# A change to a kernel

A Trainium2 kernel in raw Bass. Each change is traced through the code before it is run; then its result is given, and at the end why.

## The inputs

The reference program's inputs, by name, type and shape:

~~~text
L0_attn_x: float32 [16, 512, 128]
L0_attn_w_q: float32 [128, 128]
L0_attn_w_k: float32 [128, 32]
L0_attn_w_v: float32 [128, 32]
L0_attn_w_o: float32 [128, 128]
L0_ffn_Wr: float32 [8, 128]
L0_ffn_br: float32 [8]
L0_ffn_W1: float32 [8, 512, 128]
L0_ffn_b1: float32 [8, 512]
L0_ffn_W2: float32 [8, 128, 512]
L0_ffn_b2: float32 [8, 128]
L0_ffn_gamma: float32 [128]
L0_ffn_beta: float32 [128]
~~~

## The kernel

This version passes the check below. Parts that the changes do not touch are left out, as marked.

~~~python
import numpy as np
import concourse.bass as bass
from concourse import mybir
from contextlib import ExitStack
BATCH, SEQ, D = 16, 512, 128
HEADS, KV, HD = 16, 4, 8
REP = HEADS // KV
E, F = 8, 512
P = 128
T = SEQ // P
FC = F // P
QK = (HEADS + KV) * HD
QKV = QK + KV * HD
CAP, EPS, THETA = 50.0, 1e-5, 10000.0
TERMS = 8
ROWS = TERMS * HD
SLOT = 1024
MASKS = 5
DW = D + 2
SLOTS = 5
TILES = BATCH * T
PICKS = 2
HALVES = 2
HB = BATCH // HALVES
HT = HB * T
NT = HT * PICKS + E - 1
NSLOT = HALVES * NT
LAG, H_LAG = 4, 2
STEPS = BATCH * KV
X_RING, O_RING = 9, 4
LEAD = X_RING // 2
W_RING, B_RING = 4, 8
X_LOADS = 4
PICK_RING = 3
W_LOADS = 10
MISC_RING = 2
T_RING = 3
ZERO_ROWS, ZERO_DMAS = 9, 8
assert ZERO_ROWS * ZERO_DMAS >= NT
NEWTON = 11
FIRST_SLOT_STEP, LAST_SLOT_STEP = 12, 55
FIRST_SCATTER, SCATTERS_A_STEP = (3, 19), (8, 6)
COMBINE_AT = {36 + 2 * c: c for c in range(HB)} | {56 + c: HB + c for c in range(HB)}
GROUPS = [range(0, 4), range(4, 8), range(8, 12), range(12, 14), range(14, 16)]
FINISH = {43: [0], 44: [1], 45: [2], 46: [3], 51: [4], 52: [5], 53: [6], 54: [7], 60: [8], 61: [9], 62: [10, 11], 63: [12, 13]}
def opening():
# ... lines 47 to 50 left out
    for k, part in enumerate(rms):
# ... lines 52 to 56 left out
        if k + 2 < HB:
            out += [("x_norm", k + 2)]
    return out + [("k_transpose", 0, 0), ("k_transpose", 0, 1)] + [("q_transpose", 0, t) for t in range(T)]
def router_extras():
    at = {n: [] for n in range(STEPS + KV)}
# ... lines 62 to 73 left out
    at[18] += [("count", 1), ("total", 1), ("rank", 1)]
    return at
def attention_step(b, g):
    def s(k):
        return ("scores", b, g, k)
    return ((("normalise_x", b + 1), s(0), s(1), "slot", ("y_transpose", b - 1, 2), s(2), "slot", ("exp", b, 0, 0),
             ("x_transpose", b + 1), s(3), ("pv", b - 1, 3, 0), "slot", s(4), ("pv", b - 1, 3, 1), "slot", ("exp", b, 0, 1),
             ("qkv", b + 1, 0), ("qkv", b + 1, 1), "slot"),
# ... lines 82 to 90 left out
def make_order():
    out, extras = opening(), router_extras()
    slots_done, scattered = 0, [0, 0]
    for n in range(STEPS + KV):
        b, g = n // KV, n % KV
        step = list(attention_step(b, g))
        span = LAST_SLOT_STEP - FIRST_SLOT_STEP
        want = (NSLOT + LAG) * min(max(n + 1 - FIRST_SLOT_STEP, 0), span) // span
        count = want - slots_done
        places = [i for i, part in enumerate(step) if part == "slot"]
# ... lines 101 to 104 left out
        step = [part for part in step if part != "slot"]
        if not count:
            for u, k in ((0, 1), (1, 4)):
                step.remove(("exp", b, g, u))
# ... lines 109 to 127 left out
        for part in step:
            if part[0] in ATTENTION and not 0 <= part[1] < BATCH:
                continue
            out.append(part)
    assert slots_done == NSLOT + LAG and scattered == [HT * PICKS] * 2
    out += [("finish", c) for c in GROUPS[-1]]
    assert len(set(out)) == len(out)
    return out
ATTENTION = ("normalise_x", "scores", "y_transpose", "exp", "x_transpose", "pv", "qkv", "qk_rms", "y_tok", "split", "out_proj",
             "k_transpose", "q_transpose")
MISC = ("y_transpose", "y_tok", "out_proj", "x_transpose", "qkv", "k_transpose", "q_transpose", "slot", "router_transpose", "router",
        "count", "total", "rank")
ORDER = make_order()
USE = {part: n for n, part in enumerate(part for part in ORDER if part[0] in MISC)}
def diag_slots():
    place = {}
    for pair in range(2):
        first, second = (0, 1) if pair == 0 else (3, 4)
        for a in range(2):
            h = 2 * pair + a
            place[h, 0] = first * SLOT + 512 * a
            place[h, 3] = second * SLOT + 512 * a
            place[h, 1] = second * SLOT + 512 * a + 128
            place[h, 2] = 2 * SLOT + 512 * a + 256 * pair
    return place
PLACE = diag_slots()
def build_program(nc, x, w_q, w_k, w_v, w_o, b1t, w1t, w2t, wrt, br, b2, gamma, beta, rope, out):
# ... lines 155 to 157 left out
    ALU = mybir.AluOpType
    ACT = mybir.ActivationFunctionType
    X = mybir.AxisListType.X
    ctx = ExitStack()
    with ctx:
        def sb(name, shape, dt=f32):
            return ctx.enter_context(nc.sbuf_tensor(name, shape, dt))
        def sem(name):
            return ctx.enter_context(nc.semaphore(name))
        rows_in = [nc.dram_tensor(f"rows_in{h}", [ZERO_DMAS * ZERO_ROWS * P, DW], f32).ap() for h in range(HALVES)]
        rows_out = [nc.dram_tensor(f"rows_out{h}", [PICKS * (HT * P + ZERO_ROWS * P), D], f32).ap() for h in range(HALVES)]
# ... lines 169 to 176 left out
        br_sb = sb("br_sb", [P, E])
        b1_t = [sb(f"b1_t{i}", [P, FC]) for i in range(B_RING)]
        b2_t = [sb(f"b2_t{i}", [P, D]) for i in range(W_RING)]
        gb = sb("gb", [P, 2, D])
# ... lines 181 to 184 left out
        before = sb("before", [P, P], bf16)
# ... lines 186 to 214 left out
        slot_i = sb("slot_i", [P, PICKS, TILES], i32)
        tile_e = sb("tile_e", [P, NSLOT], i32)
        tile_rev = sb("tile_rev", [P, NSLOT])
        xsT = [sb(f"xsT{i}", [P, P]) for i in range(T_RING)]
        hT = [sb(f"hT{i}", [P, F]) for i in range(T_RING)]
        o_row = [sb(f"o_row{i}", [P, D]) for i in range(O_RING)]
        o_idx = [sb(f"o_idx{i}", [P, 1], i32) for i in range(O_RING)]
        xs = [sb(f"xs{i}", [P, DW]) for i in range(X_RING)]
        space = sb("space", [P, 3456])
        def cuts(of=space):
            at = [0]
            def cut(n, dt=f32):
                v = of[:, at[0]:at[0] + n]
                at[0] += n
                assert at[0] <= of.shape[1], at[0]
                return v if dt == f32 else v.bitcast(dt)
            return cut
        cut = cuts()
        lg = cut(HT * E).rearrange("p (t e) -> p t e", e=E)
        both = cut(2 * HT * E)
        lg2 = both[:, 0:HT * E].rearrange("p (t e) -> p t e", e=E)
        r_tmp = both[:, HT * E:2 * HT * E].rearrange("p (t e) -> p t e", e=E)
        rank = both.rearrange("p (e c) -> p e c", e=E)
        oh_b = cut(PICKS * HT * E // 2, bf16).rearrange("p (e c) -> p e c", e=E)
        tot_b = cut(E * P // 2, bf16).rearrange("p (e c) -> p e c", e=E)
        cmp = cut((E - 1) * NT).rearrange("p (e n) -> p e n", e=E - 1)
        tile_f = cut(NT)
        m12 = cut(PICKS * HT).rearrange("p (j t) -> p j t", j=PICKS)
        r_idx = cut(HT)
        gap = cut(HT)
        gap_e = cut(HT)
        slot_f = cut(PICKS * HT).rearrange("p (j t) -> p j t", j=PICKS)
        nt, inc1, inc2, start = (cut(E) for _ in range(4))
        cnt_i = cut(E, i32)
        rxT = [cut(T * P) for _ in range(2)]
        cut = cuts()
        picked = [cut(T * PICKS * D).rearrange("p (t j d) -> p t j d", t=T, j=PICKS) for _ in range(PICK_RING)]
        c_mv = cut(TILES * 2).rearrange("p (t k) -> p t k", k=2)
        c_ve, c_rstd, c_tmp = (cut(TILES) for _ in range(3))
        zero_rows = probs[1][:, 0:ZERO_ROWS * DW]
        ps_score = [ctx.enter_context(nc.psum_tensor(f"ps_score{i}", [P, SLOT], f32)) for i in range(2)]
        ps_y = ctx.enter_context(nc.psum_tensor("ps_y", [P, SEQ], f32))
        ps_hid = ctx.enter_context(nc.psum_tensor("ps_hid", [P, F], f32))
        ps_misc = [ctx.enter_context(nc.psum_tensor(f"ps_misc{i}", [P, 512], f32)) for i in range(MISC_RING)]
        x_loaded = [sem(f"x_loaded{i}") for i in range(X_LOADS)]
        w_loaded, consts_made = sem("w_loaded"), sem("consts_made")
        zeroed, zero_made = [sem(f"zeroed{i}") for i in range(HALVES)], sem("zero_made")
        stat_done, aggr_done, ln_chain = sem("stat_done"), sem("aggr_done"), sem("ln_chain")
        shift_ready, act_xn, dve_xn, router_xn = sem("shift_ready"), sem("act_xn"), sem("dve_xn"), sem("router_xn")
        route, gap_ready, gap_exp, slots_ready = sem("route"), sem("gap_ready"), sem("gap_exp"), sem("slots_ready")
        onehot_ready, tot_ready = sem("onehot_ready"), sem("tot_ready")
        scattered = [sem(f"scattered{i}") for i in range(HALVES)]
        tile_e_ready = sem("tile_e_ready")
        xn_ready = sem("xn_ready")
        misc_full, misc_free = sem("misc_full"), [sem(f"misc_free{i}") for i in range(MISC_RING)]
        qk_ready, sq_ready = sem("qk_ready"), sem("sq_ready")
        ms_ready, rms_chain = sem("ms_ready"), sem("rms_chain")
        qkn_ready, rope_ready, rope_step = sem("qkn_ready"), sem("rope_ready"), sem("rope_step")
        rows_ready, split_ready = sem("rows_ready"), sem("split_ready")
        kq_ready, beta_added = sem("kq_ready"), sem("beta_added")
        score_full, score_free = sem("score_full"), sem("score_free")
        exp_done, mask_done = sem("exp_done"), sem("mask_done")
        pv_done, y_free = sem("pv_done"), sem("y_free")
        den_ready = sem("den_ready")
        xs_loaded = [sem(f"xs_loaded{i}") for i in range(X_RING)]
        w1_loaded = [sem(f"w1_loaded{i}") for i in range(W_RING)]
        w2_loaded = [sem(f"w2_loaded{i}") for i in range(W_RING)]
        hid_full, hid_free = sem("hid_full"), sem("hid_free")
        o_ready = sem("o_ready")
        o_stored = [sem(f"o_stored{i}") for i in range(O_RING)]
        picked_in = [sem(f"picked_in{i}") for i in range(PICK_RING)]
        ids_made = sem("ids_made")
        parted, summed, c_stats, c_mv_ready = sem("parted"), sem("summed"), sem("c_stats"), sem("c_mv_ready")
        c_chain = sem("c_chain")
        fin_chain, combined = sem("fin_chain"), sem("combined")
        out_stored = sem("out_stored")
        def fill(pe, part):
            n = USE[part]
            if n >= MISC_RING:
                pe.wait_ge(misc_free[n % MISC_RING], n // MISC_RING)
            return ps_misc[n % MISC_RING]
        def drain(eng, part):
            n = USE[part]
            eng.wait_ge(misc_full, n + 1)
            return ps_misc[n % MISC_RING], misc_free[n % MISC_RING]
        def freed(part):
            n = USE[part]
            return misc_free[n % MISC_RING], n // MISC_RING + 1
        roots = [part for part in ORDER if part[0] == "root"]
        def root_done(c):
            k = [r[1] <= c < r[2] for r in roots].index(True)
            return (k + 1) * (NEWTON + 1)
        def finished(c):
            return [part[1] for part in ORDER if part[0] == "finish"].index(c) + 1
        block = ctx.enter_context(nc.Block())
        @block.sync
        def _(sp):
            def weights(pairs):
                for dst, src in pairs:
                    sp.dma_start(dst, src).then_inc(w_loaded, 16)
            for b in range(BATCH):
                q = b % X_LOADS
                if b >= X_LOADS:
                    sp.wait_ge(x_loaded[q], 16 * (b // X_LOADS))
                sp.dma_start(x_res[:, b * T * D:(b + 1) * T * D].rearrange("p (t d) -> p t d", t=T),
                             x[b].rearrange("(t p) d -> p t d", p=P)).then_inc(x_loaded[q], 16)
                if b == 0:
                    weights(((w_qkv[:, 0:HEADS * HD], w_q), (w_qkv[:, HEADS * HD:QK], w_k), (w_qkv[:, QK:QKV], w_v)))
                elif b == X_LOADS - 1:
                    weights(((wr_sb[:, :], wrt), (br_sb[:, :], br.rearrange("(o e) -> o e", o=1).broadcast_to([P, E])),
                             (cos2[:, :, :], rope[0].rearrange("(t p) d -> p t d", p=P)),
                             (sin2[:, :, :], rope[1].rearrange("(t p) d -> p t d", p=P)), (w_out[:, :], w_o),
                             (gb[:, 0, :], gamma.rearrange("(o e) -> o e", o=1).broadcast_to([P, D])),
                             (gb[:, 1, :], beta.rearrange("(o e) -> o e", o=1).broadcast_to([P, D]))))
            sp.wait_ge(zero_made, 2)
            span = P * ZERO_ROWS
            for h in range(HALVES):
                for n in range(ZERO_DMAS):
                    sp.dma_start(rows_in[h][n * span:(n + 1) * span, :].rearrange("(p r) d -> p (r d)", r=ZERO_ROWS),
                                 zero_rows).then_inc(zeroed[h], 16)
            def load_rows(n):
                if n % NT == 0:
                    sp.wait_ge(scattered[n // NT], 16 * HT * PICKS)
                sp.dma_start(xs[n % X_RING][:, :], rows_in[n // NT][n % NT * P:(n % NT + 1) * P, :]).then_inc(xs_loaded[n % X_RING], 16)
            def load_w1(n):
                if n % NT == 0:
                    sp.wait_ge(tile_e_ready, 2 * (n // NT + 1))
                if n >= W_RING:
                    sp.wait_ge(hid_full, n - W_RING + 1)
                e = sp.value_load(tile_e[0:1, n:n + 1], min_val=0, max_val=E - 1)
                sp.dma_start(w1_t[n % W_RING][:, :], w1t[:, bass.ds(e * F, F)]).then_inc(w1_loaded[n % W_RING], 16)
                sp.dma_start(b1_t[n % B_RING][:, :], b1t[:, bass.ds(e * FC, FC)]).then_inc(w1_loaded[n % W_RING], 16)
            def load_w2(n):
                e = sp.value_load(tile_e[0:1, n:n + 1], min_val=0, max_val=E - 1)
                sp.dma_start(w2_t[n % W_RING][:, :].rearrange("p (k d) -> p k d", d=D),
                             w2t[:, bass.ds(e * FC, FC), :]).then_inc(w2_loaded[n % W_RING], 16)
                sp.dma_start(b2_t[n % W_RING][:, :], b2[bass.ds(e, 1), :].broadcast_to([P, D])).then_inc(w2_loaded[n % W_RING], 16)
            def slot(s):
                if s == 0:
                    for n in range(LEAD):
                        load_rows(n)
                    load_w1(0)
                if s + LEAD < NSLOT:
                    load_rows(s + LEAD)
                if s + 1 < NSLOT:
                    load_w1(s + 1)
                m = s - LAG
                if m >= 0:
                    sp.wait_ge(o_ready, m + 1)
                if s < NSLOT:
                    load_w2(s)
            def picks(c):
                if c % HB == 0:
                    done = NT * (c // HB + 1)
                    for k in range(O_RING):
                        sp.wait_ge(o_stored[k], 16 * len(range(k, done, O_RING)))
                if c >= PICK_RING:
                    sp.wait_ge(summed, c - PICK_RING + 1)
                rows = PICKS * T * P
                sp.dma_start(picked[c % PICK_RING],
                             rows_out[c // HB][c % HB * rows:(c % HB + 1) * rows, :].rearrange("(t p j) d -> p t j d", p=P, j=PICKS))\
                    .then_inc(picked_in[c % PICK_RING], 16)
            def finish(c):
                sp.wait_ge(combined, finished(c))
                sp.dma_start(out[c].rearrange("(t p) d -> p t d", p=P),
                             u[:, c % HB * T:(c % HB + 1) * T, :]).then_inc(out_stored, 16)
# ... lines 381 to 427 left out
            def scatter(h, n):
                if n == 0:
                    pool.wait_ge(slots_ready, h + 1)
                    pool.wait_ge(zeroed[h], 16 * ZERO_DMAS)
                    pool.wait_ge(router_xn, h + 1)
                    pool.wait_ge(ids_made, 1)
                t, j = h * HT + n // PICKS, n % PICKS
                pool.indirect_dma_start(rows_in[h], bass.IndirectOffsetOnAxis(ap=slot_i[:, j, t:t + 1], axis=0),
                                        xn_half[:, t % HT, :], None).then_inc(scattered[h], 16)
            def slot(s):
                m = s - LAG
                if m >= 0:
                    pool.wait_ge(o_ready, m + 1)
                    pool.indirect_dma_start(rows_out[m // NT], bass.IndirectOffsetOnAxis(ap=o_idx[m % O_RING][:, :], axis=0),
                                            o_row[m % O_RING][:, :], None).then_inc(o_stored[m % O_RING], 16)
            for part, *a in ORDER:
                if part == "exp":
                    mask(*a)
                elif part == "scatter":
                    scatter(*a)
                elif part == "slot":
                    slot(*a)
        @block.scalar
        def _(act):
            def tanh(b, g, k):
                n = b * 4 + g
                if n == 1 and k == 0:
                    for h in range(HALVES):
                        act.wait_ge(zeroed[h], 16 * ZERO_DMAS)
                act.wait_ge(score_full, n * SLOTS + (k + 1))
                if k == 0 and n >= 2:
                    act.wait_ge(pv_done, n - 1)
                nc.scalar.activation(probs[g % 2][:, k * SLOT:(k + 1) * SLOT], ps_score[(SLOTS * g + k) % 2][:, :],
                                     ACT.Tanh, scale=1.0 / (CAP * HD ** 0.5)).then_inc(score_free, 1)
            def exp(b, g, unit):
                k0, k1 = ((0, 2), (2, SLOTS))[unit]
                act.wait_ge(score_free, (b * 4 + g) * SLOTS + k1)
                v = probs[g % 2][:, k0 * SLOT:k1 * SLOT]
                nc.scalar.activation(v, v, ACT.Exp, scale=CAP).then_inc(exp_done, 1)
            def x_norm(c):
                act.wait_ge(shift_ready, [c < r[2] for r in roots].index(True) + 1)
                for t in range(c * T, (c + 1) * T):
                    last = nc.scalar.activation(xn_half[:, t, 0:D], x_res[:, t * D:(t + 1) * D], ACT.Identity,
                                                scale=rstd[:, t:t + 1], bias=shift[:, t:t + 1])
                last.then_inc(act_xn, 1)
            def take_router(part):
                bank, free = drain(act, part)
                nc.scalar.activation(rxT[part[1] % 2], bank[:, :], ACT.Copy).then_inc(free, 1)
            def gap_exponent(h):
                act.wait_ge(gap_ready, h + 1)
                nc.scalar.activation(gap_e, gap, ACT.Exp).then_inc(gap_exp, 1)
            def hidden(s):
                m = s - H_LAG
                if not 0 <= m < NSLOT:
                    return
                act.wait_ge(hid_full, m + 1)
                for c in range(FC):
                    last = nc.scalar.activation(hT[m % T_RING][:, c * P:(c + 1) * P], ps_hid[:, c * P:(c + 1) * P],
                                                ACT.Relu, bias=b1_t[m % B_RING][:, c:c + 1])
                last.then_inc(hid_free, 1)
            for item in ORDER:
                part, *a = item
                if part == "scores":
                    tanh(*a)
                elif part == "exp":
                    exp(*a)
                elif part == "x_norm":
                    if a[0] < HB:
                        x_norm(*a)
                elif part == "router_transpose":
                    if a[0] < HB:
                        take_router(item)
                elif part == "count":
                    gap_exponent(*a)
                elif part == "slot":
                    hidden(*a)
        @block.tensor
        def _(pe):
            pe.wait_ge(consts_made, 12)
            def scores(b, g, k):
                par, n = b % 2, (b * 4 + g) * SLOTS + k
                if g == 0 and k == 0:
                    pe.wait_ge(kq_ready, b + 1)
                if n >= 2:
                    pe.wait_ge(score_free, n - 1)
                dst = ps_score[n % 2]
                for (h, i), at in sorted(PLACE.items(), key=lambda it: (it[1] % 512, it[1])):
                    if at // SLOT != k:
                        continue
                    head = REP * g + h
                    at -= k * SLOT
                    cols = SEQ - P * i
                    rows = slice(ROWS * (head % 2), ROWS * (head % 2) + ROWS)
                    last = nc.tensor.matmul(dst[:, at:at + cols], kT[par][rows, (g - head % 2) % KV, i * P:(i + 1) * P],
                                            qT[par][rows, head // 2, i * P:SEQ], start=(at % 512 == 0), stop=True,
                                            skip_group_check=True)
                last.then_inc(score_full, 1)
            def pv(b, g, half):
                n = b * 4 + g
                if half == 0:
                    pe.wait_ge(mask_done, n * MASKS + MASKS)
                    if n >= 1:
                        pe.wait_ge(y_free, n)
                for i in (0,) if half == 0 else range(1, T):
                    for h in range(REP):
                        at = PLACE[h, i]
                        last = nc.tensor.matmul(ps_y[32 * h:32 * h + 32, i * P:SEQ], v_aug[b % 2][:, i, g, :],
# ... lines 535 to 538 left out
            def four_transposes(bank, part):
                for t in range(T):
                    last = nc.tensor.transpose(bank[:, t * P:(t + 1) * P], part(t), ident[:, :])
                last.then_inc(misc_full, 1)
            def y_transpose(item):
                _, b, g = item
                pe.wait_ge(y_free, b * 4 + (g + 1))
                four_transposes(fill(pe, item), lambda t: y_raw[g % 2][:, t * P:(t + 1) * P])
            def y_tok_transpose(item):
                pe.wait_ge(*freed(("y_transpose", item[1], KV - 1)))
                four_transposes(fill(pe, item), lambda t: y_tok[:, t, :])
            def out_proj(item):
                pe.wait_ge(*freed(("y_tok", item[1])))
                bank = fill(pe, item)
                for t in range(T):
                    last = nc.tensor.matmul(bank[:, t * P:(t + 1) * P], yT[:, t * P:(t + 1) * P], w_out[:, :],
                                            start=(t == 0), stop=True, skip_group_check=True)
                last.then_inc(misc_full, 1)
            def x_transpose(item):
                pe.wait_ge(xn_ready, item[1] * T + T)
                four_transposes(fill(pe, item), lambda t: xn[:, t, :])
            def qkv(item):
                _, b, half = item
                if b == 0:
                    pe.wait_ge(w_loaded, 16 * W_LOADS)
                pe.wait_ge(*freed(("x_transpose", b)))
                bank = fill(pe, item)
                for v in range(2):
                    t = 2 * half + v
                    last = nc.tensor.matmul(bank[:, v * QKV:(v + 1) * QKV], xnT[:, t * P:(t + 1) * P], w_qkv[:, :],
                                            start=(v == 0), stop=True, skip_group_check=True)
                last.then_inc(misc_full, 1)
            def k_transpose(item):
                _, b, which = item
                pe.wait_ge(rows_ready, b * 9 + 9)
                bank = fill(pe, item)[:, :].bitcast(bf16)
                for v in range(2):
                    for t in range(T):
                        at, pair = (v * T + t) * P, 2 * which + v
                        last = nc.tensor.transpose(bank[:, at:at + P],
                                                   k_rows[:, t, pair:pair + 2, :, :].rearrange("p v r d -> p (v r d)"),
                                                   ident_b[:, :])
                last.then_inc(misc_full, 1)
            def q_transpose(item):
                t = item[2]
                bank = fill(pe, item)[:, :].bitcast(bf16)
                for j in range(HEADS // 2):
                    last = nc.tensor.transpose(bank[:, j * P:(j + 1) * P],
                                               q_rows[:, t, 2 * j:2 * j + 2, :, :].rearrange("p h r d -> p (h r d)"),
                                               ident_b[:, :])
                last.then_inc(misc_full, 1)
            def router_transpose(item):
                c = item[1]
                if c < HB:
                    pe.wait_ge(act_xn, c + 1)
                else:
                    pe.wait_ge(dve_xn, (c - HB + 1) * T)
                four_transposes(fill(pe, item), lambda t: xn_half[:, (c * T + t) % HT, 0:D])
            def router(item):
                c = item[1]
                pe.wait_ge(*freed(("router_transpose", c)))
                bank = fill(pe, item)
                for t in range(T):
                    last = nc.tensor.matmul(bank[:, t * E:(t + 1) * E], rxT[c % 2][:, t * P:(t + 1) * P], wr_sb[:, :],
                                            start=(t == 0), stop=True, skip_group_check=True)
                last.then_inc(misc_full, 1)
            def count(item):
                pe.wait_ge(onehot_ready, PICKS * (item[1] + 1))
                bank = fill(pe, item)
                for e in range(E):
                    last = nc.tensor.matmul(bank[0:PICKS * HT, e:e + 1], oh_b[:, e, :], ones_b[:, :], start=(e == 0), stop=True,
                                            skip_group_check=True)
                last.then_inc(misc_full, 1)
            def total(item):
                pe.wait_ge(*freed(("count", item[1])))
                bank = fill(pe, item)
                for e in range(E):
                    last = nc.tensor.matmul(bank[:, e:e + 1], tot_b[0:PICKS * HT, e, :], ones_b[0:PICKS * HT, :], start=(e == 0), stop=True,
                                            skip_group_check=True)
                last.then_inc(misc_full, 1)
            def rank_rows(item):
                bank = fill(pe, item)
                c = PICKS * HT
                nc.tensor.matmul(bank[:, :].rearrange("p (e c) -> p e c", e=E), before[:, :], oh_b[:, :, :],
                                 start=True, stop=False, skip_group_check=True)
                for e in range(E):
                    last = nc.tensor.matmul(bank[:, e * c:(e + 1) * c], tot_b[0:c, e, :], before[0:c, 0:c],
                                            start=False, stop=True, skip_group_check=True)
                last.then_inc(misc_full, 1)
            def slot(item):
                s = item[1]
                bank = fill(pe, item)
                if s < NSLOT:
                    pe.wait_ge(xs_loaded[s % X_RING], 16 * (s // X_RING + 1))
                    last = nc.tensor.transpose(bank[:, 0:P], xs[s % X_RING][:, 0:D], ident[:, :])
                m = s - LAG
                if m >= 0:
                    pe.wait_ge(w2_loaded[m % W_RING], 32 * (m // W_RING + 1))
                    pe.wait_ge(hid_free, m + 1)
                    for c in range(FC):
                        last = nc.tensor.matmul(bank[:, P:2 * P], hT[m % T_RING][:, c * P:(c + 1) * P],
                                                w2_t[m % W_RING][:, c * P:(c + 1) * P], start=(c == 0 and s >= NSLOT),
                                                stop=(c == FC - 1), skip_group_check=True)
                last.then_inc(misc_full, 1)
                m = s - H_LAG
                if 0 <= m < NSLOT:
                    pe.wait_ge(w1_loaded[m % W_RING], 32 * (m // W_RING + 1))
                    pe.wait_ge(*freed(("slot", m)))
                    if m >= 1:
                        pe.wait_ge(hid_free, m)
                    for c in range(FC):
                        last = nc.tensor.matmul(ps_hid[:, c * P:(c + 1) * P], w1_t[m % W_RING][:, c * P:(c + 1) * P],
                                                xsT[m % T_RING][:, :], start=(c == 0), stop=True, skip_group_check=True)
                    last.then_inc(hid_full, 1)
            for item in ORDER:
                part, *a = item
                if part == "scores":
                    scores(*a)
                elif part == "pv":
                    pv(*a)
                elif part == "y_transpose":
                    y_transpose(item)
                elif part == "y_tok":
                    y_tok_transpose(item)
                elif part == "out_proj":
                    out_proj(item)
                elif part == "x_transpose":
                    x_transpose(item)
                elif part == "qkv":
                    qkv(item)
                elif part == "k_transpose":
                    k_transpose(item)
                elif part == "q_transpose":
                    q_transpose(item)
                elif part == "router_transpose":
                    router_transpose(item)
                elif part == "router":
                    router(item)
                elif part == "count":
                    count(item)
                elif part == "total":
                    total(item)
                elif part == "rank":
                    rank_rows(item)
                elif part == "slot":
                    slot(item)
        @block.vector
        def _(dve):
            V = nc.vector
            V.memset(zero_rows, 0.0).then_inc(zero_made, 1)
            def newton(sem_, base, a, y, tmp, parts=(0, 1)):
                def step(n):
                    for k, ins in enumerate((lambda: V.tensor_tensor(tmp, y, y, ALU.mult),
                                             lambda: V.scalar_tensor_tensor(tmp, tmp, -0.5, a, ALU.mult, ALU.mult),
                                             lambda: V.scalar_tensor_tensor(y, tmp, 1.5, y, ALU.add, ALU.mult))):
                        dve.wait_ge(sem_, base + 3 * n + k + 2)
                        ins().then_inc(sem_, 1)
                if 0 in parts:
                    V.tensor_scalar(tmp.bitcast(i32), a.bitcast(i32), 1, None, ALU.logical_shift_right).then_inc(sem_, 1)
                    dve.wait_ge(sem_, base + 1)
                    V.tensor_scalar(y.bitcast(i32), tmp.bitcast(i32), -1.0, float(0x5f3759df), ALU.mult, ALU.add).then_inc(sem_, 1)
                    step(0)
                if 1 in parts:
                    step(1)
                    step(2)
            def row_stats(b):
                dve.wait_ge(x_loaded[b % X_LOADS], 16 * (b // X_LOADS + 1))
                for t in range(T):
                    V.bn_stats(stats[b % 2][:, t, :], x_res[:, (b * T + t) * D:(b * T + t + 1) * D]).then_inc(stat_done, 1)
                dve.wait_ge(stat_done, b * T + T)
                for t in range(T):
                    V.bn_aggr(mv[:, b * T + t, :], stats[b % 2][:, t, :]).then_inc(aggr_done, 1)
            def row_root(item):
                _, b0, b1 = item
                base = roots.index(item) * (NEWTON + 1)
                v = slice(b0 * T, b1 * T)
                dve.wait_ge(aggr_done, b1 * T)
                V.tensor_scalar(ve[:, v], mv[:, v, 1], EPS, None, ALU.add).then_inc(ln_chain, 1)
                dve.wait_ge(ln_chain, base + 1)
                newton(ln_chain, base + 1, ve[:, v], rstd[:, v], nr_tmp[:, v])
                if b1 <= HB:
                    dve.wait_ge(ln_chain, base + 1 + NEWTON)
                    V.scalar_tensor_tensor(shift[:, v], mv[:, v, 0], -1.0, rstd[:, v], ALU.mult, ALU.mult).then_inc(shift_ready, 1)
            def x_norm(c):
                if c == HB:
                    dve.wait_ge(scattered[0], 16 * HT * PICKS)
                dve.wait_ge(ln_chain, root_done(c))
                for t in range(c * T, (c + 1) * T):
                    V.tensor_scalar(xn_half[:, t - HT, 0:D], x_res[:, t * D:(t + 1) * D], mv[:, t:t + 1, 0], rstd[:, t:t + 1],
                                    ALU.subtract, ALU.mult).then_inc(dve_xn, 1)
            def normalise(b):
                dve.wait_ge(ln_chain, root_done(b))
                for t in range(T):
                    V.tensor_scalar(xn[:, t, :], x_res[:, (b * T + t) * D:(b * T + t + 1) * D],
                                    mv[:, b * T + t:b * T + t + 1, 0], rstd[:, b * T + t:b * T + t + 1],
                                    ALU.subtract, ALU.mult).then_inc(xn_ready, 1)
            def take(item, dst):
                bank, free = drain(dve, item)
                V.tensor_copy(dst, bank[:, :]).then_inc(free, 1)
            def take_qkv(item):
                _, b, half = item
                if b == 0:
                    dve.wait_ge(consts_made, 12)
                    dve.wait_ge(w_loaded, 16 * W_LOADS)
                bank, free = drain(dve, item)
                bank = bank[:, 0:2 * QKV].rearrange("p (u c) -> p u c", u=2)
                V.tensor_copy(qk[:, 2 * half:2 * half + 2, :, :].rearrange("p u h d -> p u (h d)"),
                              bank[:, :, 0:QK]).then_inc(qk_ready, 1)
                V.tensor_copy(v_aug[b % 2][:, 2 * half:2 * half + 2, :, 0:HD],
                              bank[:, :, QK:QKV].rearrange("p u (g d) -> p u g d", g=KV)).then_inc(free, 1)
            def qk_square(b):
                dve.wait_ge(qk_ready, 2 * b + 2)
                V.tensor_tensor(qk_a[:, :, :, :], qk[:, :, :, :], qk[:, :, :, :], ALU.mult).then_inc(sq_ready, 1)
                dve.wait_ge(sq_ready, b + 1)
                V.tensor_reduce(ms[:, :], qk_a[:, :, :, :].rearrange("p t h d -> p (t h) d"), X, ALU.add).then_inc(ms_ready, 1)
                dve.wait_ge(ms_ready, 2 * b + 1)
                V.tensor_scalar(ms[:, :], ms[:, :], 1.0 / HD, EPS, ALU.mult, ALU.add).then_inc(ms_ready, 1)
            def qk_root(b, parts):
                dve.wait_ge(ms_ready, 2 * b + 2)
                newton(rms_chain, b * NEWTON, ms[:, :], rms[:, :], rms_tmp[:, :], parts)
            by_head = [P, T, HEADS + KV, HD]
            def qk_scale(b):
                dve.wait_ge(rms_chain, b * NEWTON + NEWTON)
                v = qk[:, :, :, :].rearrange("p t h d -> p (t h) d")
                V.tensor_tensor(v, v, rms[:, :].unsqueeze(2).broadcast_to([P, T * (HEADS + KV), HD]), ALU.mult).then_inc(qkn_ready, 1)
                dve.wait_ge(qkn_ready, b + 1)
                V.tensor_tensor(qk_a[:, :, :, :], qk[:, :, :, :], cos2[:, :, :].unsqueeze(2).broadcast_to(by_head),
                                ALU.mult).then_inc(rope_step, 1)
            def qk_rotate(b):
                for half in range(2):
                    o, s = HD // 2 * half, HD // 2 * (1 - half)
                    V.tensor_tensor(qk_b[:, :, :, o:o + HD // 2], qk[:, :, :, s:s + HD // 2],
                                    sin2[:, :, o:o + HD // 2].unsqueeze(2).broadcast_to([P, T, HEADS + KV, HD // 2]),
                                    ALU.mult).then_inc(rope_step, 1)
                dve.wait_ge(rope_step, 3 * b + 3)
                V.tensor_tensor(qk_a[:, :, :, :], qk_a[:, :, :, :], qk_b[:, :, :, :], ALU.add).then_inc(rope_ready, 1)
            qk_rms = (qk_square, lambda b: qk_root(b, (0,)), lambda b: qk_root(b, (1,)), qk_scale, qk_rotate)
            def split_first(b):
                dve.wait_ge(rope_ready, b + 1)
                V.tensor_copy(parts[0][:, :, :, :], qk_a[:, :, :, :]).then_inc(split_ready, 1)
                dve.wait_ge(split_ready, 4 * b + 1)
                V.tensor_tensor(qk_b[:, :, :, :], qk_a[:, :, :, :], parts[0][:, :, :, :], ALU.subtract).then_inc(split_ready, 1)
            def split_rest(b):
                dve.wait_ge(split_ready, 4 * b + 2)
                V.tensor_copy(parts[1][:, :, :, :], qk_b[:, :, :, :]).then_inc(split_ready, 1)
                dve.wait_ge(split_ready, 4 * b + 3)
                V.tensor_tensor(parts[2][:, :, :, :], qk_b[:, :, :, :], parts[1][:, :, :, :], ALU.subtract).then_inc(split_ready, 1)
# ... lines 786 to 798 left out
            def take_k(item):
                _, b, which = item
                bank, free = drain(dve, item)
                V.tensor_copy(kT[b % 2][:, 2 * which:2 * which + 2, :],
                              bank[:, :].bitcast(bf16).rearrange("p (u c) -> p u c", u=2)).then_inc(free, 1)
            def take_q(item):
                _, b, t = item
                bank, free = drain(dve, item)
                V.tensor_copy(qT[b % 2][:, :, t * P:(t + 1) * P],
                              bank[:, :].bitcast(bf16).rearrange("p (j c) -> p j c", c=P)).then_inc(free, 1)
                if t == T - 1:
                    for back in range(2):
                        dve.wait_ge(*freed(("q_transpose", b, t - back)))
                    dve.sem_inc(kq_ready, 1)
            def take_y(b, g):
                dve.wait_ge(pv_done, b * 4 + (g + 1))
                V.tensor_copy(y_raw[g % 2][:, :], ps_y[:, :]).then_inc(y_free, 1)
# ... lines 816 to 826 left out
            def add_out(item):
                b = item[1]
                bank, free = drain(dve, item)
                v = x_res[:, b * T * D:(b + 1) * T * D]
                V.tensor_tensor(v, v, bank[:, :], ALU.add).then_inc(free, 1)
                dve.wait_ge(*freed(item))
                v = v.rearrange("p (t d) -> p t d", t=T)
                V.tensor_tensor(v, v, gb[:, 1, :].unsqueeze(1).broadcast_to([P, T, D]), ALU.add).then_inc(beta_added, 1)
            steps = [0]
            def link(ins):
                ins.then_inc(route, 1)
                steps[0] += 1
                dve.wait_ge(route, steps[0])
            by_e = [P, HT, E]
            rev = rev_e[:, :].unsqueeze(1).broadcast_to(by_e)
            def take_logits(item):
                c = item[1]
                bank, free = drain(dve, item)
                t = c % HB * T
                V.tensor_tensor(lg[:, t:t + T, :], bank[:, 0:T * E].rearrange("p (t e) -> p t e", e=E),
                                br_sb[:, :].unsqueeze(1).broadcast_to([P, T, E]), ALU.add).then_inc(free, 1)
            def top(h):
                for back in range(2):
# ... lines 850 to 853 left out
                for j in range(PICKS):
                    link(V.tensor_reduce(m12[:, j, :], logits, X, ALU.max))
                    link(V.tensor_tensor(r_tmp, logits, m12[:, j, :].unsqueeze(2).broadcast_to(by_e), ALU.is_equal))
                    link(V.tensor_tensor(r_tmp, r_tmp, rev, ALU.mult))
                    link(V.tensor_reduce(r_idx, r_tmp, X, ALU.max))
                    link(V.tensor_tensor(r_tmp, rev, r_idx.unsqueeze(2).broadcast_to(by_e), ALU.is_equal))
                    V.tensor_copy(oh_b[:, :, j * HT:(j + 1) * HT], r_tmp.rearrange("p t e -> p e t")).then_inc(onehot_ready, 1)
                    if j == 0:
                        V.tensor_copy(xn_half[:, :, D + 1], r_idx).then_inc(router_xn, 1)
                        link(V.scalar_tensor_tensor(lg2.rearrange("p t e -> p (t e)"), r_tmp.rearrange("p t e -> p (t e)"),
                                                    -1e30, lg.rearrange("p t e -> p (t e)"), ALU.mult, ALU.add))
                        logits = lg2
                V.tensor_tensor(gap, m12[:, 1, :], m12[:, 0, :], ALU.subtract).then_inc(gap_ready, 1)
            def spread_count(item):
                n = PICKS * HT
                bank, free = drain(dve, item)
                V.tensor_copy(tot_b[0:n], bank[0:n, 0:E].unsqueeze(2).broadcast_to([n, E, P])).then_inc(free, 1)
            incl = inc2
            def starts(item):
                bank, free = drain(dve, item)
                V.tensor_scalar(cnt_i, bank[:, 0:E], float(P - 1), None, ALU.add).then_inc(free, 1)
                dve.wait_ge(*freed(item))
                link(V.tensor_scalar(cnt_i, cnt_i, 7, None, ALU.logical_shift_right))
                link(V.tensor_copy(nt, cnt_i))
                a, b_ = nt, inc2
                for sh in (1, 2, 4):
                    link(V.tensor_copy(b_[:, 0:sh], a[:, 0:sh]))
                    link(V.tensor_tensor(b_[:, sh:E], a[:, sh:E], a[:, 0:E - sh], ALU.add))
                    a, b_ = b_, (inc2 if b_ is inc1 else inc1)
                assert a is incl
                link(V.tensor_tensor(start, incl, nt, ALU.subtract))
                link(V.tensor_scalar(start, start, float(P), None, ALU.mult))
            def place_rows(item):
                h = item[1]
                bank, free = drain(dve, item)
                v = slice(h * HT, (h + 1) * HT)
                V.tensor_tensor(rank, bank[:, :].rearrange("p (e c) -> p e c", e=E),
                                start.unsqueeze(2).broadcast_to([P, E, PICKS * HT]), ALU.add).then_inc(free, 1)
                dve.wait_ge(*freed(item))
                link(V.tensor_tensor(rank, rank, oh_b, ALU.mult))
                link(V.tensor_reduce(slot_f.rearrange("p j t -> p (j t)"), rank.rearrange("p e c -> p c e"), X, ALU.add))
                V.tensor_copy(slot_i[:, :, v], slot_f).then_inc(slots_ready, 1)
                n = slice(h * NT, (h + 1) * NT)
                link(V.tensor_tensor(cmp, slot_nr[:, :].unsqueeze(1).broadcast_to([P, E - 1, NT]),
                                     incl[:, 0:E - 1].unsqueeze(2).broadcast_to([P, E - 1, NT]), ALU.is_ge))
                link(V.tensor_reduce(tile_f, cmp.rearrange("p e n -> p n e"), X, ALU.add))
                V.tensor_scalar(tile_rev[:, n], tile_f, -1.0, float(E), ALU.mult, ALU.add).then_inc(tile_e_ready, 1)
                V.tensor_copy(tile_e[:, n], tile_f).then_inc(tile_e_ready, 1)
                dve.wait_ge(gap_exp, h + 1)
                link(V.tensor_scalar(weight[:, v], gap_e, 1.0, None, ALU.add))
                link(V.reciprocal(weight[:, v], weight[:, v]))
            def slot(item):
                s = item[1]
                m = s - LAG
                bank, free = drain(dve, item)
                if s < NSLOT:
                    last = V.tensor_copy(xsT[s % T_RING][:, :], bank[:, 0:P])
                if m >= 0:
                    if m >= O_RING:
                        dve.wait_ge(o_stored[m % O_RING], 16 * (m // O_RING))
                    V.scalar_tensor_tensor(o_idx[m % O_RING][:, :], xs[m % X_RING][:, D + 1:D + 2], tile_rev[:, m:m + 1],
                                           xs[m % X_RING][:, D:D + 1], ALU.not_equal, ALU.add)
                    last = V.tensor_tensor(o_row[m % O_RING][:, :], bank[:, P:2 * P], b2_t[m % W_RING][:, :], ALU.add)
                last.then_inc(free, 1)
                if m >= 0:
                    dve.wait_ge(*freed(item))
                    V.tensor_tensor(o_row[m % O_RING][:, :], o_row[m % O_RING][:, :], xs[m % X_RING][:, 0:D], ALU.add).then_inc(o_ready, 1)
            def sum_picks(c):
                both = picked[c % PICK_RING]
                dve.wait_ge(picked_in[c % PICK_RING], 16 * (c // PICK_RING + 1))
                V.tensor_tensor(both[:, :, 0, :], both[:, :, 0, :], both[:, :, 1, :], ALU.subtract).then_inc(parted, 1)
                dve.wait_ge(parted, c + 1)
                if c == HB:
                    dve.wait_ge(out_stored, 16 * HB)
                tiles = range(c * T, (c + 1) * T)
                for t in tiles:
                    last = V.scalar_tensor_tensor(u[:, t % HT, :], both[:, t % T, 0, :], weight[:, t:t + 1], both[:, t % T, 1, :],
                                                  ALU.mult, ALU.add)
                last.then_inc(summed, 1)
                dve.wait_ge(summed, c + 1)
                for t in tiles:
                    last = V.bn_stats(stats[0][:, t % T, :], u[:, t % HT, :])
                last.then_inc(c_stats, 1)
                dve.wait_ge(c_stats, c + 1)
                for t in tiles:
                    last = V.bn_aggr(c_mv[:, t, :], stats[0][:, t % T, :])
                last.then_inc(c_mv_ready, 1)
            def group_root(i):
                v = slice(GROUPS[i][0] * T, (GROUPS[i][-1] + 1) * T)
                base = i * (NEWTON + 1)
                dve.wait_ge(c_mv_ready, GROUPS[i][-1] + 1)
                V.tensor_scalar(c_ve[:, v], c_mv[:, v, 1], EPS, None, ALU.add).then_inc(c_chain, 1)
                dve.wait_ge(c_chain, base + 1)
                newton(c_chain, base + 1, c_ve[:, v], c_rstd[:, v], c_tmp[:, v])
            def finish(c):
                group = [c in group for group in GROUPS].index(True)
                dve.wait_ge(c_chain, (group + 1) * (NEWTON + 1))
                dve.wait_ge(beta_added, c + 1)
                for t in range(c * T, (c + 1) * T):
                    v = u[:, t % HT, :]
                    last = V.scalar_tensor_tensor(v, v, c_mv[:, t:t + 1, 0], gb[:, 0, :], ALU.subtract, ALU.mult)
                last.then_inc(fin_chain, 1)
                dve.wait_ge(fin_chain, finished(c))
                for t in range(c * T, (c + 1) * T):
                    v = u[:, t % HT, :]
                    last = V.scalar_tensor_tensor(v, v, c_rstd[:, t:t + 1], x_res[:, t * D:(t + 1) * D], ALU.mult, ALU.add)
                last.then_inc(combined, 1)
            for item in ORDER:
                part, *a = item
                if part == "stats":
                    row_stats(*a)
                elif part == "root":
                    row_root(item)
                elif part == "x_norm":
                    if a[0] >= HB:
                        x_norm(*a)
                elif part == "normalise_x":
                    normalise(*a)
                elif part == "x_transpose":
                    take(item, xnT[:, :])
                elif part == "qkv":
                    take_qkv(item)
                elif part == "qk_rms":
                    qk_rms[a[1]](a[0])
                elif part == "split":
                    split[a[1]](a[0])
                elif part == "k_transpose":
                    take_k(item)
                elif part == "q_transpose":
                    take_q(item)
                elif part == "pv":
                    if a[2] == 1:
                        take_y(a[0], a[1])
                elif part == "y_transpose":
                    normalise_y(item)
                elif part == "y_tok":
                    take(item, yT[:, :])
                elif part == "out_proj":
                    add_out(item)
                elif part == "router_transpose":
                    if a[0] >= HB:
                        take(item, rxT[a[0] % 2])
                elif part == "router":
                    take_logits(item)
                elif part == "top":
                    top(*a)
                elif part == "count":
                    spread_count(item)
                elif part == "total":
                    starts(item)
                elif part == "rank":
                    place_rows(item)
                elif part == "slot":
                    slot(item)
                elif part == "sum":
                    sum_picks(*a)
                elif part == "group_root":
                    group_root(*a)
                elif part == "finish":
                    finish(*a)
def kernel(**inputs):
    import concourse.bacc as bacc
    from concourse.bass_utils import run_bass_kernel_spmd
    nc = bacc.Bacc("TRN2", target_bir_lowering=False, num_devices=1)
    get = {n: np.asarray(a) for n, a in inputs.items()}
    inv_freq = (1.0 / THETA ** (np.arange(0, HD, 2, dtype=np.float32) / np.float32(HD))).astype(np.float32)
    angle = np.arange(SEQ, dtype=np.float32)[:, None] * inv_freq[None, :]
    cos, sin = np.cos(angle), np.sin(angle)
    rope = np.stack([np.concatenate([cos, cos], 1), np.concatenate([-sin, sin], 1)])
    laid = {
        "x": get["L0_attn_x"],
        "w_q": get["L0_attn_w_q"], "w_k": get["L0_attn_w_k"], "w_v": get["L0_attn_w_v"], "w_o": get["L0_attn_w_o"],
        "b1t": get["L0_ffn_b1"].reshape(E * FC, P).T,
        "w1t": get["L0_ffn_W1"].transpose(2, 0, 1).reshape(D, E * F),
        "w2t": get["L0_ffn_W2"].transpose(0, 2, 1).reshape(E * FC, P, D).transpose(1, 0, 2),
        "wrt": get["L0_ffn_Wr"].T,
        "br": get["L0_ffn_br"], "b2": get["L0_ffn_b2"], "gamma": get["L0_ffn_gamma"], "beta": get["L0_ffn_beta"],
        "rope": rope.astype(np.float32),
    }
    laid = {n: np.ascontiguousarray(a) for n, a in laid.items()}
    args = {n: nc.dram_tensor(f"in_{n}", a.shape, mybir.dt.from_np(a.dtype), kind="ExternalInput").ap() for n, a in laid.items()}
    out = nc.dram_tensor("out_0", (BATCH, SEQ, D), mybir.dt.float32, kind="ExternalOutput").ap()
    build_program(nc, out=out, **args)
    r = run_bass_kernel_spmd(nc, [{f"in_{n}": a for n, a in laid.items()}], core_ids=[0])
    return r.results[0]["out_0"]
~~~

## The check

Each version is built for the chip and then run in the instruction-level simulator with its race detector on. The run must end, and the outputs must be finite and agree with the reference within bounds. A version can fail by a data race, a semaphore race, a deadlock, NaN or inf, wrong values, a read of memory that it has not written, or a refusal by the build. The simulator fills memory that was never written with NaN and refuses most reads of bytes that still belong to an earlier tile.

## Change 1, to the kernel above

~~~diff
--- before.py
+++ after.py
@@ -279,7 +279,7 @@
         xs_loaded = [sem(f"xs_loaded{i}") for i in range(X_RING)]
         w1_loaded = [sem(f"w1_loaded{i}") for i in range(W_RING)]
         w2_loaded = [sem(f"w2_loaded{i}") for i in range(W_RING)]
-        hid_full, hid_free = sem("hid_full"), sem("hid_free")
+        hid_full, act_hid, dve_hid = sem("hid_full"), sem("act_hid"), sem("dve_hid")
         o_ready = sem("o_ready")
         o_stored = [sem(f"o_stored{i}") for i in range(O_RING)]
         picked_in = [sem(f"picked_in{i}") for i in range(PICK_RING)]
@@ -304,6 +304,12 @@
         def root_done(c):
             k = [r[1] <= c < r[2] for r in roots].index(True)
             return (k + 1) * (NEWTON + 1)
+        def on_dve(m):
+            return m % 4 == 3
+        def hidden_done(m):
+            if on_dve(m):
+                return dve_hid, m // 4 + 1
+            return act_hid, m + 1 - (m + 1) // 4
         def finished(c):
             return [part[1] for part in ORDER if part[0] == "finish"].index(c) + 1
         block = ctx.enter_context(nc.Block())
@@ -478,13 +484,13 @@
                 nc.scalar.activation(gap_e, gap, ACT.Exp).then_inc(gap_exp, 1)
             def hidden(s):
                 m = s - H_LAG
-                if not 0 <= m < NSLOT:
+                if not 0 <= m < NSLOT or on_dve(m):
                     return
                 act.wait_ge(hid_full, m + 1)
                 for c in range(FC):
                     last = nc.scalar.activation(hT[m % T_RING][:, c * P:(c + 1) * P], ps_hid[:, c * P:(c + 1) * P],
                                                 ACT.Relu, bias=b1_t[m % B_RING][:, c:c + 1])
-                last.then_inc(hid_free, 1)
+                last.then_inc(act_hid, 1)
             for item in ORDER:
                 part, *a = item
                 if part == "scores":
@@ -634,7 +640,7 @@
                 m = s - LAG
                 if m >= 0:
                     pe.wait_ge(w2_loaded[m % W_RING], 32 * (m // W_RING + 1))
-                    pe.wait_ge(hid_free, m + 1)
+                    pe.wait_ge(*hidden_done(m))
                     for c in range(FC):
                         last = nc.tensor.matmul(bank[:, P:2 * P], hT[m % T_RING][:, c * P:(c + 1) * P],
                                                 w2_t[m % W_RING][:, c * P:(c + 1) * P], start=(c == 0 and s >= NSLOT),
@@ -645,7 +651,7 @@
                     pe.wait_ge(w1_loaded[m % W_RING], 32 * (m // W_RING + 1))
                     pe.wait_ge(*freed(("slot", m)))
                     if m >= 1:
-                        pe.wait_ge(hid_free, m)
+                        pe.wait_ge(*hidden_done(m - 1))
                     for c in range(FC):
                         last = nc.tensor.matmul(ps_hid[:, c * P:(c + 1) * P], w1_t[m % W_RING][:, c * P:(c + 1) * P],
                                                 xsT[m % T_RING][:, :], start=(c == 0), stop=True, skip_group_check=True)
@@ -918,6 +924,15 @@
                 if m >= 0:
                     dve.wait_ge(*freed(item))
                     V.tensor_tensor(o_row[m % O_RING][:, :], o_row[m % O_RING][:, :], xs[m % X_RING][:, 0:D], ALU.add).then_inc(o_ready, 1)
+            def hidden(s):
+                m = s - H_LAG
+                if not 0 <= m < NSLOT or not on_dve(m):
+                    return
+                dve.wait_ge(hid_full, m + 1)
+                for c in range(FC):
+                    last = V.tensor_scalar(hT[m % T_RING][:, c * P:(c + 1) * P], ps_hid[:, c * P:(c + 1) * P],
+                                           b1_t[m % B_RING][:, c:c + 1], 0.0, ALU.add, ALU.max)
+                last.then_inc(dve_hid, 1)
             def sum_picks(c):
                 both = picked[c % PICK_RING]
                 dve.wait_ge(picked_in[c % PICK_RING], 16 * (c // PICK_RING + 1))
@@ -1005,6 +1020,7 @@
                     place_rows(item)
                 elif part == "slot":
                     slot(item)
+                    hidden(*a)
                 elif part == "sum":
                     sum_picks(*a)
                 elif part == "group_root":
~~~

### Trace

1. The hunks, in diff order.
- Semaphores: `hid_free` goes; `act_hid` and `dve_hid` come. Net one more.
- Helpers: `on_dve(m)` is m % 4 == 3. `hidden_done(m)` gives a (semaphore, value) pair.
- ACT `hidden`: returns for m % 4 == 3, otherwise increments `act_hid`. Touches `hT`, `ps_hid`, `b1_t`.
- PE `slot`, output matmuls: wait becomes `hidden_done(m)`.
- PE `slot`, hidden matmuls: wait becomes `hidden_done(m - 1)`.
- DVE: new `hidden(s)` reads `ps_hid` and `b1_t`, writes `hT`, increments `dve_hid`.
- DVE dispatch: `hidden(*a)` runs after `slot(item)`.

2. Semaphore budget. Of the printed list, the lists give x_loaded 4, zeroed 2, scattered 2, misc_free 2, xs_loaded 9, w1 4, w2 4, o_stored 4, picked_in 3; with the single ones the total is 83 before and 84 after. The Trainium skill's page of the kernel-development guide gives 256 per core. Closed. No printed line still names `hid_free`.

3. Do the counts match? NT = 32*2 + 7 = 71, NSLOT = 142. `act_hid, m + 1 - (m + 1) // 4`: m=0 gives 1, m=1 gives 2, m=2 gives 3, m=4 gives 5-1 = 4 (increments from 0,1,2,4), m=5 gives 5, m=6 gives 7-1 = 6, m=8 gives 9-2 = 7 (0,1,2,4,5,6,8). Middle, m=70: 71-17 = 54; the numbers of form 4k+3 up to 70 are 3..67, 17 of them. Last, m=141: 142-35 = 107; 3..139 is 35 numbers. For DVE: m=3 gives 1, m=7 gives 2, m=139 gives 35. Each semaphore has a single incrementing engine, and `last.then_inc` fires once per tile. The last of four instructions carries it; the skill describes ACT and DVE queues as strict FIFO, and each engine's own four writes are covered by its last one. No other increment can meet these waits.

4. Operand legality of `V.tensor_scalar(hT..., ps_hid..., b1_t[...][:, c:c+1], 0.0, ALU.add, ALU.max)`. One PSUM fp32 tensor input, a [P,1] fp32 pointer scalar in SBUF, an immediate, SBUF fp32 output. The VectorE page on scalar operands allows a constant or a [P,1] operand; PSUM reads are open to VectorE. Widths: 128 columns in, 128 out, c*P up to 512 = F. max(x + b, 0) equals Relu(x + b) with scale 1. There is only one SBUF tensor at most, so the two-SBUF-input quadrant hazard does not arise. Values agree.

5. `ps_hid`, one bank: can PE write while DVE reads? PE in slot s, m = s-2, waits `hidden_done(m - 1)`. At s=6, m=4: wait `dve_hid` >= 1, raised by the last DVE read of tile 3. At s=5, m=3: wait `act_hid` >= 3, tile 2 done by ACT. Can ACT and DVE read the bank together? DVE reads tile 3 after `hid_full` >= 4, which was raised behind the wait for ACT's tile 2; ACT reads tile 4 after `hid_full` >= 5, raised behind `dve_hid` >= 1. So the three engines take turns, in every phase of the four-cycle.

6. `hT` ring of 3 with two writers. Is tile m-3 still being read when tile m is written? DVE m=3 writes `hT[0]`; PE reads tile 0 in slot 4. DVE waits `hid_full` >= 4, raised in PE slot 5, after slot 4's output matmuls and slot 5's (m=1). The TensorE page says matmuls complete in program order, so tile 0 reads are over. ACT m=6 writes `hT[0]` after `hid_full` >= 7, raised in slot 8, behind slot 7's output of tile 3, which waited `dve_hid` >= 1; that orders the DVE write, the PE read and the ACT overwrite. DVE m=7 writes `hT[1]` after `hid_full` >= 8, slot 9, behind output of tile 4 in slot 8, itself behind `act_hid` >= 4. Last DVE m=139 writes `hT[1]` after slot 141, behind slot 140's output of tile 136. Closed.

7. `b1_t` ring of 8: the reader is now sometimes DVE. Written data: `load_w1` posts 32 on `w1_loaded[m % 4]` (two DMAs), PE waits `32 * (m // W_RING + 1)` before the hidden matmuls, and DVE waits `hid_full` after that. With two DMAs per tile and a reload of the same ring slot only after `hid_full` >= n-3, the full count of one tile is met before the next increments it. Overwrite: `load_w1(n)` waits `hid_full` >= n-3, so matmul n-4 is done. For n=11, b1_t[3] was read by DVE tile 3; the wait is `hid_full` >= 8, tile 7's matmuls, and tile 4's matmuls already waited `dve_hid` >= 1. The chain DVE tile 3 → PE tile 4 → PE tile 7 → SP closes it. The same chain covers ACT tiles.

8. Does the new DVE wait make a cycle? DVE at slot s (m = s-2, m % 4 == 3) waits `hid_full` >= s-1, raised in PE's slot s. What must PE pass there? `misc_free` for an earlier use; `xs_loaded[s]`, issued by SP at slot s-4; `w2_loaded[s-4]`, SP slot s-4; `hidden_done(s-4)`, done at slot s-2; `w1_loaded[s-2]`, SP slot s-3; `freed(("slot", s-2))`; `hidden_done(s-3)`, ACT at slot s-1. None needs DVE beyond slot s's own body, and that body runs before `hidden(*a)`. Had `hidden` preceded `slot`, DVE would still need only PE; as written, `o_ready` for s-4 is already issued too. SP slot s-3 waits `o_ready` only up to tile s-7.

9. Could PE, on its way to slot s, be held by something later in ORDER? Printed waits of PE on `score_free`, `mask_done`, `y_free`, `kq_ready`, `rows_ready`, `xn_ready`, `act_xn`, `dve_xn`, `onehot_ready` and `freed` refer to earlier items; ACT's wait `pv_done, n - 1` does as well. SP's wait for `scattered[1]` falls at slot 67. Half 1 scatters at 6 per step from step 19, 64 in all, end at step 29, where `want` is 146*18//43 = 61, so they stand before slot 67. attention_step, make_order and mask are partly left out; placement inside a step is not visible, but the new wait asks only for a PE part of the same item.

10. Tail and misc bank. For s = 142..145, DVE `hidden` sees m = 140..143; 140 and 141 are ACT's, 142 and 143 are beyond NSLOT and return. PE's output waits reach m=141 with `act_hid` >= 107, met in slot 143. PE output of 139 in slot 143 waits `dve_hid` >= 35, met in slot 141. The DVE function is called with `a = [s]`, matching its signature.

11. DVE neighbours. Before `hidden` stands the `o_row` add, which shares no bytes with `hT`, `ps_hid` or `b1_t`. After it, the next slot writes `xsT[s % 3]`: for s=6, `xsT[0]` was read by PE's hidden matmul 3 in slot 5, behind `misc_full` of slot 6. Unchanged.

12. Weighing. No fault was found. The riskiest new access is the DVE read of `ps_hid` between PE's and ACT's uses, closed by `pe.wait_ge(*hidden_done(m - 1))` together with `dve.wait_ge(hid_full, m + 1)`. The forecast is that the version passes; the remaining doubt lies in the omitted order lines.

Verdict before the run: it passes the check (chance of passing: 94 in 100).

### Result

The version passed the check. It also gave the right result on a Trainium2 chip.

## Why change 1 passed

A near version failed with a data race:

~~~text
PsumBankConflict: PSUM bank conflict (core 0): Activation READ(ps_hid) and the earlier DVE READ(ps_hid) both use PSUM bank 5, partitions 0-31, and nothing orders them: the earlier instruction is DVE instruction #468 and engine Activation is only synchronized with DVE instructions through #460.
[cut]
~~~

From that version to this one (the hunks that bear on the fault; 3 others are left out):

~~~diff
--- before.py
+++ after.py
@@ -305,4 +305,10 @@
             k = [r[1] <= c < r[2] for r in roots].index(True)
             return (k + 1) * (NEWTON + 1)
+        def on_dve(m):
+            return m % 4 == 3
+        def hidden_done(m):
+            if on_dve(m):
+                return dve_hid, m // 4 + 1
+            return act_hid, m + 1 - (m + 1) // 4
         def finished(c):
             return [part[1] for part in ORDER if part[0] == "finish"].index(c) + 1
@@ -479,11 +485,11 @@
             def hidden(s):
                 m = s - H_LAG
-                if not 0 <= m < NSLOT:
+                if not 0 <= m < NSLOT or on_dve(m):
                     return
                 act.wait_ge(hid_full, m + 1)
-                for c in range(FC - 1):
+                for c in range(FC):
                     last = nc.scalar.activation(hT[m % T_RING][:, c * P:(c + 1) * P], ps_hid[:, c * P:(c + 1) * P],
                                                 ACT.Relu, bias=b1_t[m % B_RING][:, c:c + 1])
-                last.then_inc(hid_free, 1)
+                last.then_inc(act_hid, 1)
             for item in ORDER:
                 part, *a = item
@@ -647,6 +652,5 @@
                     pe.wait_ge(*freed(("slot", m)))
                     if m >= 1:
-                        pe.wait_ge(hid_free, m)
-                        pe.wait_ge(hid_free_v, m)
+                        pe.wait_ge(*hidden_done(m - 1))
                     for c in range(FC):
                         last = nc.tensor.matmul(ps_hid[:, c * P:(c + 1) * P], w1_t[m % W_RING][:, c * P:(c + 1) * P],
@@ -921,12 +925,13 @@
                     dve.wait_ge(*freed(item))
                     V.tensor_tensor(o_row[m % O_RING][:, :], o_row[m % O_RING][:, :], xs[m % X_RING][:, 0:D], ALU.add).then_inc(o_ready, 1)
-            def last_hidden(s):
+            def hidden(s):
                 m = s - H_LAG
-                if not 0 <= m < NSLOT:
+                if not 0 <= m < NSLOT or not on_dve(m):
                     return
                 dve.wait_ge(hid_full, m + 1)
-                c = FC - 1
-                V.tensor_scalar(hT[m % T_RING][:, c * P:F], ps_hid[:, c * P:F], b1_t[m % B_RING][:, c:FC], 0.0, ALU.add, ALU.max)\
-                    .then_inc(hid_free_v, 1)
+                for c in range(FC):
+                    last = V.tensor_scalar(hT[m % T_RING][:, c * P:(c + 1) * P], ps_hid[:, c * P:(c + 1) * P],
+                                           b1_t[m % B_RING][:, c:c + 1], 0.0, ALU.add, ALU.max)
+                last.then_inc(dve_hid, 1)
             def sum_picks(c):
                 both = picked[c % PICK_RING]
~~~

The easiest place to break was `ps_hid`: one bank (512 fp32 columns), now read by two engines and written by a third. Each tile is read by exactly one of ACT and DVE, chosen by `on_dve(m)`. Tile 3 shows the hand-over: PE fills it only after `act_hid` reaches 3, and DVE reads it after `dve.wait_ge(hid_full, m + 1)`. PE refills the bank for tile 4 only after `pe.wait_ge(*hidden_done(m - 1))`, that is `dve_hid` at 1, and ACT starts on `hid_full` at 5. Every hand-over between the two readers therefore passes through PE.

The near version split each tile by column. ACT took `range(FC - 1)`, DVE took `c = FC - 1`, and both were released by the same `hid_full` value. PE waited for both before reusing the bank, but nothing ordered one reader against the other. The message names that: ACT and DVE READs of `ps_hid`, bank 5, with ACT synchronized with DVE only through #460 while the read is #468. The two reads are likely of the same tile; the message gives no tile. Disjoint columns do not help. The deciding rule is on the skill's PSUM page and in the message: two engines on one bank and quadrant must be ordered, reads against reads included. The chip run was right.

The trace in hindsight. Step 5 decided it: it asked "Can ACT and DVE read the bank together?" and closed it through `hid_full` and `hidden_done(m - 1)`. That is the fault the near version had. Recounted and correct: 83 and 84 semaphores, 54 and 107 for `act_hid` at tiles 70 and 141, 35 for `dve_hid` at tile 139, and the `hT` readers in slots 4, 7, 8 and 140. Step 9 leaned on placement inside a step, partly left out, and said so; the pass settles in the simulator that no deadlock follows.

To carry over. When work on one PSUM bank is shared between ACT and DVE, check that the two reads themselves are ordered, since disjoint columns do not separate them; giving each engine whole tiles, with the refill waiting on the engine that read the previous tile, provides that order here.
